# Rotary cross-attention block with layer norms and a quantised feed-forward

A Trainium2 kernel in raw Bass, and a series of changes to it. Each change is traced through the code, then its result is given.

The kernel first works through 2048 tokens in four pieces of 512: `pe` projects, `dve` multiplies by the rotary tables, `pool` subtracts and adds the products into `rot`, and each result is split into a float16 high part and a remainder in `hl`. `sp` stores these to `qk_scr` and `ksw_scr` and reads them back in chunks of 256 tokens as attention operands. Attention then runs over 16 tiles of 128 tokens as a pipeline of four steps per iteration, where `lagged` gives each engine an older tile for its later stages. The feed-forward weights are scaled, rounded and clipped between attention steps and used at the end. Counted semaphores order all work between engines and DMAs, and several buffers, such as `proj_or_probs`, serve more than one phase.

## The inputs

The reference program's inputs, by name, type and shape:

~~~text
x: float32 [32, 64, 256]
ctx_1024: float32 [32, 64, 128]
fside_BxSx2_0: float32 [32, 64, 2]
L0_xattn_Wq: float32 [256, 256]
L0_xattn_Wkv: float32 [128, 512]
L0_xattn_Wout: float32 [256, 256]
L0_xattn_bout: float32 [256]
L0_ffn_W1: float32 [1024, 256]
L0_ffn_b1: float32 [1024]
L0_ffn_W2: float32 [256, 1024]
L0_ffn_b2: float32 [256]
L0_ffn_s_act1: float32 [1]
L0_ffn_s_act2: float32 [1]
~~~

## The kernel

This version passes the check below. Parts that the changes do not touch are left out, as marked.

~~~python
import numpy as np
BATCH, SEQ, DIM, CTX = 32, 64, 256, 128
HEADS = 32
HD = DIM // HEADS
FFN = 1024
TOK = BATCH * SEQ
P = 128
TILES = TOK // P
GROUPS = 4
HG = HEADS // GROUPS
WIDE = 512
WT = WIDE // P
NWIDE = TOK // WIDE
CHUNK = 256
NCHUNK = TOK // CHUNK
KD = DIM // P
FT = FFN // P
HP = HEADS // 2
VC = HD + 1
AVN = 2 * 2 * VC
def _build(nc, t):
    import concourse.bass as bass
    from concourse import mybir
    f32, f16, bf16 = mybir.dt.float32, mybir.dt.float16, mybir.dt.bfloat16
    ALU = mybir.AluOpType
    ACT = mybir.ActivationFunctionType
    AX = mybir.AxisListType
    ReduceOp = bass.bass_isa.ReduceOp
    EPS = 1e-5
    ROUND = 1.5 * 2.0 ** 23
    SMIN, SMAX = -8.0, 7.0
    UMAX = 15.0
    QOFF = 128.0
    I32 = 2.0 ** 31
    FREQ = (1.0, float(np.float32(10000.0) ** np.float32(-0.5)))
    TWO_PI_HI = 6.28125
    TWO_PI_LO = float(2 * np.pi - 6.28125)
    PI_IN = 3.1415925
    SM_SCALE = float(1.0 / np.sqrt(HD).astype(np.float32))
    def sb(name, shape, dt=f32):
        return nc.alloc_sbuf_tensor(name, shape, dt)
    def sem(name):
        return nc.alloc_semaphore(name)
# ... lines 44 to 84 left out
    nmr = sb("nmr", [P, TILES])
    mhalf = sb("mhalf", [P, TILES])
    xln = xln_or_v[:, 0:WT * DIM].rearrange("p (n d) -> p n d", n=WT)
    xT = proj_or_probs[:, :].rearrange("p (k t) -> p k t", k=KD)
    prod = prod_or_out[:, :].rearrange("p (i t) -> p i t", i=4)
    rot = [rot_or_w[:, w * 2 * WIDE:(w + 1) * 2 * WIDE] for w in range(2)]
    v_hi = sb("v_hi", [P, TILES, DIM], f16)
    v_lo = sb("v_lo", [P, TILES, DIM], f16)
    qk = sb("qk", [P, 2, 2 * GROUPS, HG, CHUNK], f16)
    qst = sb("qst", [P, 2, GROUPS, CHUNK], f16)
    kst = sb("kst", [P, 2, GROUPS, CHUNK], f16)
    ksw = sb("ksw", [P, 2, GROUPS, CHUNK], f16)
    hl = [[b.rearrange("p (e a t) -> p e a t", a=2, e=2) for b in pair] for pair in (
        hl_buf,
        [b[:, :, :, :].rearrange("p b g t -> p (b g t)") for b in (kst, ksw)],
        [proj_or_probs[:, i * TOK:i * TOK + 2 * WIDE].bitcast(f16) for i in range(2)],
        hl_buf)]
    nmax = sb("nmax", [P, 2, HEADS])
    mrow = sb("mrow", [HEADS, 2, P], f16)
    mgrp = sb("mgrp", [P, 2, HG, P], f16)
    ones = sb("ones", [P, SEQ], f16)
    p32 = ctx_or_p32[:, :].rearrange("p (g n) -> p g n", g=GROUPS)
    p_hi, p_lo = (proj_or_probs[:, i * TOK:(i + 1) * TOK].bitcast(f16).rearrange("p (b n) -> p b n", b=2)
# ... lines 108 to 131 left out
    qk_scr = nc.dram_tensor("qk_scr", [2 * GROUPS, HG, 16, TOK], f16).ap()
    ksw_scr = nc.dram_tensor("ksw_scr", [GROUPS, P, TOK], f16).ap()
    ps = nc.alloc_psum_tensor("ps", [P, 8, 512], f32)
# ... lines 135 to 174 left out
    LD_MISC = 16 * 5
    STORES = 16 * 4
    MAX_LOADS, MAIN_LOADS = 16 * (HG + 1), 16 * (HG + 2)
    TAIL = TILES // 4
    TABLE_BANKS = (6, 7, 2, 3)
    PARTS2 = ((0, TILES - WT), (TILES - WT, TILES))
    def lagged(it, j, lag):
        if j >= lag:
            return None if isinstance(it, int) and it == TAIL else (it, j - lag)
        return None if isinstance(it, int) and it == 0 else (it - 1, j - lag + 4)
    with nc.Block() as block:
        @block.sync
        def _(sp):
            sp.dma_start(pos_sb[:, :, :], t["pos"].rearrange("(n p) c -> p n c", p=P)).then_inc(ld_pos, 16)
            sp.dma_start(x_sb[:, 0:WT, :], x_tiles[:, 0:WT, :]).then_inc(ld_x0, 16)
            sp.dma_start(ctxT[:, 0:WIDE], t["ctxT"][:, 0:WIDE]).then_inc(ld_ctx0, 16)
            sp.dma_start(wk[:, :], t["wk"]).then_inc(ld_wk, 16)
            sp.dma_start(x_sb[:, WT:TILES, :], x_tiles[:, WT:TILES, :]).then_inc(ld_x, 16)
            sp.dma_start(wq[:, :, :], t["wq"].rearrange("(k p) n -> p k n", p=P)).then_inc(ld_wq, 16)
            sp.dma_start(ctxT[:, WIDE:TOK], t["ctxT"][:, WIDE:TOK]).then_inc(ld_ctx, 16)
            sp.dma_start(w2f.rearrange("p (k n) -> p k n", k=FT),
                         t["w2"].rearrange("(k p) n -> p k n", p=P)).then_inc(ld_w2, 16)
            sp.dma_start(bout[:, :], t["bout"].rearrange("(a n) -> a n", a=1)).then_inc(ld_bout, 16)
            sp.dma_start(wo[:, :, :], t["wo"].rearrange("e p n -> p e n")).then_inc(ld_misc, 16)
            sp.dma_start(b1[:, :], t["b1"]).then_inc(ld_misc, 16)
# ... lines 200 to 203 left out
            def store_scratch(n):
                tok = slice(n * WIDE, (n + 1) * WIDE)
                for w in (1, 0):
                    sp.wait_ge(hi_ok[w], n + 1)
                    sp.wait_ge(lo_ok[w], n + 1)
                    sp.dma_start(qk_scr[w * GROUPS:(w + 1) * GROUPS].rearrange("g h (i x) t -> (g h i) x t", x=4)[:, :, tok],
                                 hl[n][w].rearrange("p e a t -> p (e a) t")).then_inc(scr_ok[n], 16)
                    if w:
                        for a in range(2):
                            sp.dma_start(ksw_scr.rearrange("g (r e a) t -> (g r) e a t", e=2, a=2)[:, :, 1 - a, tok],
                                         hl[n][1][:, :, a, :]).then_inc(scr_ok[n], 16)
            q_scr, k_scr = qk_scr[0:GROUPS], qk_scr[GROUPS:]
            def load_max_operands(tok0, b):
                tk = ds(tok0, CHUNK)
                for h in range(HG):
                    sp.dma_start(qk[16 * h:16 * h + 16, b, GROUPS:, h, :],
                                 k_scr[:, h].rearrange("g r t -> r g t")[:, :, tk]).then_inc(ld_max[b], 16)
                sp.dma_start(qst[:, b, :, :], q_scr.rearrange("g h r t -> (h r) g t")[:, :, tk]
                             ).then_inc(ld_max[b], 16)
            def load_main_operands(tok0, b):
                tk = ds(tok0, CHUNK)
                for h in range(HG):
                    sp.dma_start(qk[16 * h:16 * h + 16, b, 0:GROUPS, h, :],
                                 q_scr[:, h].rearrange("g r t -> r g t")[:, :, tk]).then_inc(ld_main[b], 16)
                sp.dma_start(kst[:, b, :, :], k_scr.rearrange("g h r t -> (h r) g t")[:, :, tk]
                             ).then_inc(ld_main[b], 16)
                sp.dma_start(ksw[:, b, :, :], ksw_scr.rearrange("g r t -> r g t")[:, :, tk]
                             ).then_inc(ld_main[b], 16)
            sp.wait_ge(bout_ok, 3)
            for i in range(3):
                sp.dma_start(bout_rows[i:i + 1, :], boutp[0:1, i, :]).then_inc(ld_rows, 16)
            store_scratch(0)
            store_scratch(1)
            sp.wait_ge(scr_ok[0], STORES)
            sp.wait_ge(zeros_ok, 4)
            load_max_operands(0, 0)
            sp.wait_ge(scr_ok[1], STORES)
            load_main_operands(0, 0)
            store_scratch(2)
            sp.wait_ge(prod_half, 4 * NWIDE)
            sp.dma_start(w1f.rearrange("p (k n) -> p k n", k=KD),
                         t["w1"].rearrange("(k p) n -> p k n", p=P)).then_inc(ld_wf, 16)
            store_scratch(3)
            def max_row(it, j):
                sp.wait_ge(m_sb, 4 * it + j + 1)
                sp.dma_start(mgrp[0:P:32, j % 2, :, :], mrow[:, j % 2, :]).then_inc(m_row, 16)
            def loads(it, last):
                max_row(it, 0)
                if isinstance(it, int) and it == 0:
                    load_max_operands(CHUNK, 1)
                load_main_operands(it * 4 * P + CHUNK, 1)
                max_row(it, 1)
                if not last:
                    load_max_operands(it * 4 * P + 2 * CHUNK, 0)
                max_row(it, 2)
                if not last:
                    load_main_operands(it * 4 * P + 2 * CHUNK, 0)
                max_row(it, 3)
                if not last:
                    load_max_operands(it * 4 * P + 3 * CHUNK, 1)
            loads(0, False)
            sp.wait_ge(scr_ok[2], STORES)
            sp.wait_ge(scr_ok[3], STORES)
            with sp.Fori(1, NCHUNK // 2 - 1) as it:
                loads(it, False)
# ... lines 269 to 275 left out
            for o in out_ok:
                sp.wait_ge(o, 16 * NWIDE // 2)
        @block.gpsimd
        def _(pool):
            pool.memset(mhalf[:, :], -0.5).then_inc(consts_ok, 1)
            pool.memset(neg128[:, :], -QOFF).then_inc(consts_ok, 1)
            pool.memset(ones3[:, :], 1.0).then_inc(consts_ok, 1)
            pool.memset(rnd[:, 0:1], ROUND).then_inc(consts_ok, 1)
            pool.memset(rnd[:, 1:2], -ROUND).then_inc(consts_ok, 1)
            pool.memset(ones[:, :], 1.0).then_inc(zeros_ok, 1)
            pool.memset(qk[:, 0, 0:GROUPS, :, :].bitcast(f32), 0.0).then_inc(zeros_ok, 1)
            def rstd1(part, first, last):
                pool.wait_ge(var_ok, part + 1)
                nc.gpsimd.tensor_tensor(rstd[:, first:last], ve[:, first:last], mhalf[:, first:last],
                                        ALU.pow).then_inc(rstd_ok, 1)
            def max_of_weights(i, count):
                pool.wait_ge(wm_ok, count)
                pool.wait_ge(rstd_ok, 2)
                nc.gpsimd.partition_all_reduce(wmaxa[:, i:i + 1], wmax[:, i:i + 1], P, ReduceOp.absmax
                                               ).then_inc(wma_ok, 1)
                pool.wait_ge(wma_ok, count)
            def rotate(n):
                for o, w in enumerate((1, 0)):
                    for h, op in enumerate((ALU.subtract, ALU.add)):
                        pool.wait_ge(prod_half, 4 * n + 2 * o + h + 1)
                        nc.gpsimd.tensor_tensor(rot[w][:, h * WIDE:(h + 1) * WIDE], prod[:, 2 * h, :],
                                                prod[:, 2 * h + 1, :], op).then_inc(rot_half, 1)
                pool.wait_ge(hi_ok[0], n + 1)
                nc.gpsimd.tensor_tensor(hl[n][0][:, :, 1, :], rot[0].rearrange("p (e t) -> p e t", e=2),
                                        hl[n][0][:, :, 0, :], ALU.subtract).then_inc(lo_ok[0], 1)
            pool.wait_ge(consts_ok, 5)
            rstd1(0, 0, WT)
            pool.memset(qk[:, 0, GROUPS:, :, :].bitcast(f32), 0.0).then_inc(zeros_ok, 1)
            pool.memset(qk[:, 1, :, :, :].bitcast(f32), 0.0).then_inc(zeros_ok, 1)
            rstd1(1, WT, TILES)
            max_of_weights(1, 1)
            for n in range(NWIDE - 1):
                rotate(n)
            pool.wait_ge(xT_ps, KD * NWIDE)
            pool.memset(xln_or_v[:, :], 0.0).then_inc(dch2, 1)
            rotate(3)
            pool.wait_ge(dch2, 1)
            pool.wait_ge(lo_ok[0], NWIDE)
            for b in range(2):
                v = vmov[64 * b:64 * b + 64, :, 0, :].rearrange("p u (h s e c) -> p u h s e c", s=2, e=2, c=VC)
                for u in range(2):
                    pool.memset(v[:, u, :, b, :, HD], 1.0).then_inc(dch2, 1)
            pool.wait_ge(dch2, 5)
            def low_part(it, ph):
                for g in range(GROUPS):
                    pool.wait_ge(exp_ok, GROUPS * (4 * it + ph) + g + 1)
                    cols = slice(512 * g, 512 * g + 512)
                    nc.gpsimd.tensor_tensor(p_lo[:, ph % 2, cols], p32[:, g, :], p_hi[:, ph % 2, cols],
                                            ALU.subtract).then_inc(plo_ok, 1)
            low_part(0, 0)
            low_part(0, 1)
            pool.wait_ge(plo_ok, 2 * GROUPS)
            max_of_weights(0, 2)
            low_part(0, 2)
            with pool.Fori(1, TAIL) as it:
                for j in range(4):
                    low_part(*lagged(it, j, 1))
            low_part(TAIL - 1, 3)
            for part, (first, last) in enumerate(PARTS2):
                pool.wait_ge(var2_ok, part + 1)
                nc.gpsimd.tensor_tensor(rstd[:, first:last], ve[:, first:last], mhalf[:, first:last],
                                        ALU.pow).then_inc(rstd2_ok, 1)
        @block.scalar
        def _(act):
            act.dma_start(ident[:, :], t["ident"]).then_inc(ld_id, 16)
            act.dma_start(sel[:, :], t["sel"]).then_inc(ld_id, 16)
            act.dma_start(wv[:, :], t["wv"]).then_inc(ld_wv, 16)
            act.wait_ge(consts_ok, 5)
            act.wait_ge(trig_arg, 1)
            nc.scalar.activation(trig[:, :], y8[:, :], ACT.Sin).then_inc(trig_ok, 1)
            def v_high(r):
                act.wait_ge(v_ps, r + 1)
                nc.scalar.activation(v_hi[:, r * WT:(r + 1) * WT, :].rearrange("p n d -> p (n d)"),
                                     ps[:, 6:8, :].rearrange("p b n -> p (b n)"), ACT.Copy).then_inc(vhi_ok, 1)
            def xT_copy(n):
                for k in range(KD):
                    act.wait_ge(xT_ps, KD * n + k + 1)
                    nc.scalar.activation(xT[:, k, ds(n * WIDE, WIDE)], ps[:, k, :], ACT.Copy).then_inc(xT_sb, 1)
            def norm1(n):
                if isinstance(n, int) and n < 2:
                    act.wait_ge(nmr_ok, n + 1)
                if not (isinstance(n, int) and n == 0):
                    act.wait_ge(xT_ps, KD * n)
                for i in range(WT):
                    ins = nc.scalar.activation(
                        xln[:, i, :], x_sb[:, ds(n * WT + i, 1), :].rearrange("p o d -> p (o d)"), ACT.Identity,
                        scale=rstd[:, ds(n * WT + i, 1)], bias=nmr[:, ds(n * WT + i, 1)])
                ins.then_inc(xln_ok, 1)
            def high_part(n, w):
                act.wait_ge(rot_half, 4 * n + 4 - 2 * w)
                if n == NWIDE - 1:
                    act.wait_ge(scr_ok[0], STORES)
                nc.scalar.activation(hl[n][w][:, :, 0, :], rot[w].rearrange("p (e t) -> p e t", e=2),
                                     ACT.Copy).then_inc(hi_ok[w], 1)
            norm1(0)
            xT_copy(0)
            act.wait_ge(trigT_ps, 1)
            nc.scalar.activation(trigT[:, :], ps[0:24, 2:4, :].bitcast(bf16).rearrange("p b n -> p (b n)"),
                                 ACT.Copy).then_inc(trigT_sb, 1)
            for i in range(8):
                act.wait_ge(tab_ps, i + 1)
                nc.scalar.activation(cs[:, i // 4, (i % 4) * WIDE:(i % 4 + 1) * WIDE],
                                     ps[:, TABLE_BANKS[i % 4], :], ACT.Copy).then_inc(tab_sb, 1)
            norm1(1)
            v_high(0)
            for n in range(NWIDE):
# ... lines 387 to 392 left out
                if n + 2 < NWIDE:
                    norm1(n + 2)
            def weight_scale(i):
                wf = (w1f, w2f[:, :])[i]
                act.wait_ge(isw_ok, 2 - i)
                nc.scalar.activation(wf, wf, ACT.Identity, scale=ISW[:, i:i + 1], bias=rnd[:, 0:1]).then_inc(wr_ok, 1)
            def weight_round(i):
                wf, q = ((w1f, w1q), (w2f[:, :], w2q))[i]
                act.wait_ge(wr_ok, 2 - i)
                for w in range(2):
                    act.wait_ge(lo_ok[w], NWIDE)
                nc.scalar.activation(q.rearrange("p k n -> p (k n)"), wf, ACT.Identity,
                                     bias=rnd[:, 1:2]).then_inc(wu_ok, 1)
            def exps(it, ph, gs):
                p = 4 * it + ph
                for g in gs:
                    act.wait_ge(st_ps, GROUPS * p + g + 1)
                    if not (isinstance(it, int) and p < 1):
                        act.wait_ge(plo_ok, GROUPS * (p - 1) + g + 1)
                    if isinstance(it, int) and p == 0 and g == 0:
                        act.wait_ge(scr_ok[2], STORES)
                    if not (isinstance(it, int) and p < 2):
                        act.wait_ge(av_ps, 2 * (p - 1))
                    src = ps[:, 2 + g % 2, :]
                    nc.scalar.activation(p32[:, g, :], src, ACT.Exp, scale=SM_SCALE)
                    nc.scalar.activation(p_hi[:, ph % 2, 512 * g:512 * g + 512], src, ACT.Exp,
                                         scale=SM_SCALE).then_inc(exp_ok, 1)
            def v_copy(it, j):
                if isinstance(it, int) and 4 * it + j < 1:
                    act.wait_ge(dch2, 5)
                    act.wait_ge(vlo_ok, NWIDE)
                if not (isinstance(it, int) and 4 * it + j < 2):
                    act.wait_ge(av_ps, 2 * (4 * it + j - 1))
# ... lines 426 to 433 left out
            def max_copy(it, ph):
                p = 4 * it + ph
                act.wait_ge(m_ps, p + 1)
                if not (isinstance(it, int) and p < 2):
                    act.wait_ge(m_row, 16 * (p - 1))
                nc.scalar.activation(mrow[:, ph % 2, :], ps[0:HEADS, 6, 256:384], ACT.Copy).then_inc(m_sb, 1)
            def oT_copy(it, ph):
                p = 4 * it + ph
                act.wait_ge(ot_ps, p + 1)
                if not (isinstance(it, int) and p < 1):
                    act.wait_ge(wo_ps, p)
                nc.scalar.activation(oT.rearrange("p e s q -> p s e q"),
                                     ps[:, 6, 0:256].rearrange("p (s e q) -> p s e q", s=2, e=2),
                                     ACT.Copy).then_inc(ot_sb, 1)
            def step(it, j):
                l, m, tail = lagged(it, j, 1), lagged(it, j, 3), isinstance(it, int) and it == TAIL
                if l:
                    v_copy(*l)
                    exps(*l, (0, 1))
                if m:
                    oT_copy(*m)
                if l:
                    exps(*l, (2,))
                if not tail:
                    max_copy(it, j)
                if l:
                    exps(*l, (3,))
                if isinstance(it, int) and it == 0:
                    if j == 0:
                        weight_scale(1)
                        weight_round(1)
                    if j == 3:
                        weight_scale(0)
                if tail and j == 0:
                    weight_round(0)
            for j in range(4):
                step(0, j)
            with act.Fori(1, TAIL) as it:
                for j in range(4):
                    step(it, j)
            for j in range(3):
                step(TAIL, j)
            def xqT_copy(n):
                act.wait_ge(xqT_ps, n + 1)
                if n:
                    act.wait_ge(h_ps, FT * n)
                nc.scalar.activation(xqT[:, :, :].rearrange("p k t -> p (k t)"), ps[:, 0, :].bitcast(bf16),
                                     ACT.Copy).then_inc(xqT_sb, 1)
            def hidden(n):
                for f in range(FT):
                    act.wait_ge(h_ps, FT * n + f + 1)
                    if f == 0 and n > 1:
                        act.wait_ge(y_ps, 2 * (n - 1))
                    nc.scalar.activation(hq[n % 2][:, f, :], ps[:, 1 + f % 4, :], ACT.Identity, scale=UA[:, 0:1],
                                         bias=b1u[:, f:f + 1]).then_inc(h_sb, 1)
# ... lines 489 to 495 left out
        def _(dve):
            V = nc.vector
            chain = [0]
            def link(ins):
                chain[0] += 1
                ins.then_inc(dch, 1)
                dve.wait_ge(dch, chain[0])
# ... lines 503 to 515 left out
            def row_stats(tile):
                V.bn_stats(bnst[:, ds(tile, 1), :].rearrange("p o s -> p (o s)"),
                           x_sb[:, ds(tile, 1), :].rearrange("p o d -> p (o d)")).then_inc(bn_ok, 1)
            def variance(part, first, last, rows, done):
                dve.wait_ge(bn_ok, rows)
                b, m, v = bnst[:, first:last, :], mv[:, first:last, :], ve[:, first:last]
                V.tensor_tensor(m[:, :, 1], b[:, :, 1], b[:, :, 4], ALU.subtract)
                V.tensor_tensor(m[:, :, 0], b[:, :, 1], b[:, :, 4], ALU.add)
                V.scalar_tensor_tensor(out=v, in0=b[:, :, 2], scalar=EPS * DIM, in1=b[:, :, 5],
                                       op0=ALU.add, op1=ALU.add).then_inc(ag_ok, 1)
                dve.wait_ge(ag_ok, 2 * part + 1)
                V.tensor_tensor(m[:, :, 1], m[:, :, 1], m[:, :, 1], ALU.mult)
                V.tensor_scalar(m[:, :, 0], m[:, :, 0], 0.5, None, ALU.mult)
                V.tensor_scalar(v, v, 1.0 / DIM, None, ALU.mult).then_inc(ag_ok, 1)
                dve.wait_ge(ag_ok, 2 * part + 2)
                V.scalar_tensor_tensor(out=v, in0=m[:, :, 1], scalar=0.25, in1=v,
                                       op0=ALU.mult, op1=ALU.add).then_inc(done, 1)
            def three_parts(row, parts, done):
                for i in range(3):
                    V.tensor_copy(parts[:, i, :], row).then_inc(done, 1)
                    dve.wait_ge(done, i + 1)
                    if i < 2:
                        link(V.tensor_tensor(row, row, parts[:, i, :], ALU.subtract))
            def mean_over_deviation(part, first, last):
                dve.wait_ge(rstd_ok, part + 1)
                V.scalar_tensor_tensor(out=nmr[:, first:last], in0=mv[:, first:last, 0], scalar=-1.0,
                                       in1=rstd[:, first:last], op0=ALU.mult, op1=ALU.mult).then_inc(nmr_ok, 1)
            def v_low(r):
                dve.wait_ge(vhi_ok, r + 1)
                V.tensor_tensor(v_lo[:, r * WT:(r + 1) * WT, :].rearrange("p n d -> p (n d)"),
                                ps[:, 6:8, :].rearrange("p b n -> p (b n)"),
                                v_hi[:, r * WT:(r + 1) * WT, :].rearrange("p n d -> p (n d)"),
                                ALU.subtract).then_inc(vlo_ok, 1)
            def k_low(n):
                dve.wait_ge(hi_ok[1], n + 1)
                V.tensor_tensor(hl[n][1][:, :, 1, :], rot[1].rearrange("p (e t) -> p e t", e=2),
                                hl[n][1][:, :, 0, :], ALU.subtract).then_inc(lo_ok[1], 1)
            def weight_max(i):
                dve.wait_ge((ld_wf, ld_w2)[i], 16)
                V.tensor_reduce(wmax[:, i:i + 1], (w1f, w2f[:, :])[i], AX.X, ALU.max,
                                apply_absolute_value=True).then_inc(wm_ok, 1)
            def weight_scale(i):
                dve.wait_ge(wma_ok, 2 - i)
                link(V.tensor_scalar(SW[:, i:i + 1], wmaxa[:, i:i + 1], 1.0 / SMAX, None, ALU.mult))
                V.reciprocal(ISW[:, i:i + 1], SW[:, i:i + 1]).then_inc(isw_ok, 1)
            def biases():
                dve.wait_ge(ld_misc, LD_MISC)
                V.reciprocal(IS12, s12[:, :])
                link(V.tensor_tensor(C12, s12[:, :], SW, ALU.mult))
                link(V.reciprocal(IC12, C12))
                V.tensor_tensor(UA[:, 0:1], C12[:, 0:1], IS12[:, 1:2], ALU.mult)
                V.tensor_scalar(b1i[:, :], b1[:, :], IC12[:, 0:1], -I32, ALU.mult, ALU.max)
                link(V.tensor_scalar(b2i[:, :], b2[:, :], IC12[0:1, 1:2], -I32, ALU.mult, ALU.max))
                V.tensor_scalar(b1i[:, :], b1i[:, :], I32, ROUND, ALU.min, ALU.add)
                link(V.tensor_scalar(b2i[:, :], b2i[:, :], I32, ROUND, ALU.min, ALU.add))
                V.tensor_scalar(b1i[:, :], b1i[:, :], ROUND, UA[:, 0:1], ALU.subtract, ALU.mult)
                link(V.tensor_scalar(b2i[:, :], b2i[:, :], ROUND, None, ALU.subtract))
                V.tensor_scalar(b1u[:, :], b1i[:, :], QOFF, None, ALU.add).then_inc(bu_ok, 1)
            def weight_clip(i):
                dve.wait_ge(wu_ok, 2 - i)
                q = (w1q, w2q)[i].rearrange("p k n -> p (k n)")
                V.tensor_scalar(q, q, SMIN, SMAX, ALU.max, ALU.min).then_inc(wq_ok, 1)
            def products(n, w):
                o = 1 - w
                if True:
                    dve.wait_ge(proj_ps[w], n + 1)
                    for h in range(2):
                        if not (isinstance(n, int) and n == 0 and o == 0):
                            dve.wait_ge(rot_half, 4 * n + 2 * o + h - 1)
                        for eo, trg in ((0, h), (1, 1 - h)):
                            ins = V.tensor_tensor(prod[:, 2 * h + eo, :], ps[:, 2 + 2 * w + eo, :],
                                                  cs[:, trg, ds(n * WIDE, WIDE)], ALU.mult)
                        ins.then_inc(prod_half, 1)
# ... lines 589 to 602 left out
            V.tensor_copy(ident16[:, :], ident[:, :]).then_inc(consts_ok, 1)
            dve.wait_ge(ld_x, 16)
            with dve.Fori(1, NWIDE) as n:
                for i in range(WT):
                    row_stats(n * WT + i)
            variance(1, WT, TILES, TILES, var_ok)
            mean_over_deviation(1, WT, TILES)
            weight_max(1)
            dve.wait_ge(ld_bout, 16)
            three_parts(bout[:, :], boutp, bout_ok)
            dve.wait_ge(tab_sb, 8)
            for n in range(NWIDE):
                products(n, 1)
                v_low(n)
                products(n, 0)
                k_low(n)
                if n == 0:
                    weight_scale(1)
            def reduces(it, ph, gs):
                p = 4 * it + ph
                for g in gs:
                    dve.wait_ge(s_ps, GROUPS * p + g + 1)
                    V.tensor_reduce(nmax[:, ph % 2, HG * g:HG * g + HG],
                                    ps[:, g % 2, :].rearrange("p (h k) -> p h k", k=SEQ), AX.X, ALU.max,
                                    negate=True).then_inc(s_red, 1)
            def normalise(it, ph):
                p = 4 * it + ph
                dve.wait_ge(av_ps, 2 * (p + 1))
                for e in range(2):
                    av = ps[64 * e:64 * e + 64, 4:6, 0:HP // 2 * AVN].rearrange(
                        "p b (h e c) -> p b h e c", e=2, c=VC)[:, :, :, e, :]
                    V.reciprocal(rden[64 * e:64 * e + 64, :].rearrange("p (b h) -> p b h", b=2),
                                 av[:, :, :, HD]).then_inc(rd_ok, 1)
                dve.wait_ge(rd_ok, 2 * (p + 1))
                if not (isinstance(it, int) and p < 1):
                    dve.wait_ge(ot_ps, p)
                for e in range(2):
                    for q in range(2):
                        av = ps[64 * e:64 * e + 64, 4:6, 0:HP // 2 * AVN].rearrange(
                            "p b (h s e c) -> p b h s e c", s=2, e=2, c=VC)[:, :, :, q, e, :]
                        rd = rden[64 * e:64 * e + 64, :].rearrange("p (b h s) -> p b h s", b=2, s=2)[:, :, :, q]
                        ins = V.tensor_tensor(
                            on[64 * e:64 * e + 64, q, :, :].rearrange("p (b h) d -> p b h d", b=2),
                            av[:, :, :, 0:HD], rd.unsqueeze(3).to_broadcast([64, 2, HP // 2, HD]), ALU.mult)
                ins.then_inc(on_ok, 1)
            def residual(it, ph):
                p = 4 * it + ph
                dve.wait_ge(wo_ps, p + 1)
                xt = x_sb[:, ds(p, 1), :].rearrange("p o d -> p (o d)")
                V.tensor_tensor(xt, ps[:, 7, 0:DIM], xt, ALU.add).then_inc(x1_ok, 1)
            def step(it, j):
                tail = isinstance(it, int) and it == TAIL
                if (m := lagged(it, j, 3)):
                    normalise(*m)
                if not tail:
                    reduces(it, j, (0, 1))
                if (l := lagged(it, j, 4)):
                    residual(*l)
                if not tail:
                    reduces(it, j, (2, 3))
                if isinstance(it, int) and it == 0:
                    if j == 1:
                        weight_max(0)
                    if j == 3:
                        weight_scale(0)
                        biases()
                if (m := lagged(it, j, 4)):
                    dve.wait_ge(x1_ok, 4 * m[0] + m[1] + 1)
                    row_stats(4 * m[0] + m[1])
                if isinstance(it, int) and it == TAIL:
                    after_tail_step(j)
            def norm2_factors(part):
                first, last = PARTS2[part]
                dve.wait_ge(rstd2_ok, part + 1)
                V.tensor_scalar(rs[:, first:last], rstd[:, first:last], IS12[:, 0:1], None, ALU.mult).then_inc(rs_ok, 1)
            def norm2(n):
                dve.wait_ge(rs_ok, 1 if n < NWIDE - 1 else 2)
                for i in range(WT):
                    tl = n * WT + i
                    ins = V.tensor_scalar(xq[:, i, :], x_sb[:, tl, :], mv[:, tl, 0:1], rs[:, tl:tl + 1],
                                          ALU.subtract, ALU.mult)
                ins.then_inc(xqa_ok, 1)
                if n:
                    dve.wait_ge(xqT_ps, n)
                dve.wait_ge(xqa_ok, n + 1)
                V.tensor_scalar(xq16[:, :, :], xq[:, :, :], ROUND, ROUND, ALU.add, ALU.subtract).then_inc(xqb_ok, 1)
                dve.wait_ge(xqb_ok, n + 1)
                V.tensor_scalar(xq16[:, :, :], xq16[:, :, :], SMIN, SMAX, ALU.max, ALU.min).then_inc(xq_ok, 1)
            def clip_hidden(n, fs):
                for f in fs:
                    dve.wait_ge(h_sb, FT * n + f + 2)
                    h = hq[n % 2][:, f:f + 2, :]
                    V.tensor_scalar(h, h, QOFF, QOFF + UMAX, ALU.max, ALU.min).then_inc(h_ok, 1)
            def finish(n, b):
                dve.wait_ge(y_ps, 2 * n + b + 1)
                if b == 0 and n > 1:
                    dve.wait_ge(out_ok[n % 2], 16 * (n // 2))
                V.scalar_tensor_tensor(
                    out=outt[:, n % 2, 2 * b:2 * b + 2, :].rearrange("p n d -> p (n d)"),
                    in0=ps[:, 5 + b, :], scalar=C12[:, 1:2],
                    in1=x_sb[:, n * WT + 2 * b:n * WT + 2 * b + 2, :].rearrange("p n d -> p (n d)"),
                    op0=ALU.mult, op1=ALU.add).then_inc(y_ok, 1)
            def constant_row():
                dve.wait_ge(r2_ps, 1)
                link(V.tensor_tensor(r2[:, :], ps[0:1, 7, 0:DIM], b2i[:, :], ALU.add))
                three_parts(r2[:, :], r2p, r2_ok)
            def after_tail_step(j):
                if j == 0:
                    weight_clip(1)
                    variance(2, *PARTS2[0], TILES + PARTS2[0][1], var2_ok)
                if j == 1:
                    norm2_factors(0)
                    norm2(0)
                if j == 2:
                    weight_clip(0)
                    norm2(1)
                if j == 3:
                    variance(3, *PARTS2[1], 2 * TILES, var2_ok)
                    constant_row()
                    norm2_factors(1)
            for j in range(4):
# ... lines 724 to 738 left out
        def _(pe):
            T = nc.tensor
            def v_round(r):
                if r:
                    pe.wait_ge(vhi_ok, r)
                    pe.wait_ge(vlo_ok, r)
                for i in range(WT):
                    tl = r * WT + i
                    ins = T.matmul(ps[:, 6 + i // 2, (i % 2) * DIM:(i % 2 + 1) * DIM],
                                   ctxT[:, tl * P:(tl + 1) * P], wv[:, :], start=True, stop=True)
                ins.then_inc(v_ps, 1)
# ... lines 750 to 764 left out
            def project_q(n):
                if n:
                    pe.wait_ge(prod_half, 4 * n)
                pe.wait_ge(xT_sb, KD * (n + 1))
                for eo in range(2):
                    for k in range(KD):
                        ins = T.matmul(ps[:, 2 + eo, :], wq[:, k, eo * P:(eo + 1) * P],
                                       xT[:, k, n * WIDE:(n + 1) * WIDE], start=(k == 0), stop=(k == KD - 1))
                ins.then_inc(proj_ps[0], 1)
# ... lines 774 to 784 left out
            pe.wait_ge(trigT_sb, 1)
            for i in range(8):
                if i >= 4:
                    pe.wait_ge(tab_sb, i - 3)
                T.matmul(ps[:, TABLE_BANKS[i % 4], :], sel16[:, (i // 4) * P:(i // 4 + 1) * P],
                         trigT[:, (i % 4) * WIDE:(i % 4 + 1) * WIDE], start=True, stop=True).then_inc(tab_ps, 1)
            pe.wait_ge(ld_wv, 16)
            pe.wait_ge(tab_sb, 6)
            v_round(0)
            pe.wait_ge(ld_wq, 16)
            pe.wait_ge(tab_sb, 8)
            project_q(0)
            pe.wait_ge(ld_ctx, 16)
            for n in range(1, NWIDE):
                project_k(n)
                x_transposes(n)
                v_round(n)
                project_q(n)
            def max_logits(it, ph, gs):
                p, b = 4 * it + ph, ph // 2
                if gs[0] == 0:
                    pe.wait_ge(ld_max[b], MAX_LOADS * (it + 1))
                for g in gs:
                    if not (isinstance(it, int) and GROUPS * p + g < 2):
                        pe.wait_ge(s_red, GROUPS * p + g - 1)
                    for s in range(2):
                        c = (ph % 2) * P + s * SEQ
                        ins = T.matmul(ps[64 * s:64 * s + 64, g % 2, :], qst[:, b, g, c:c + SEQ],
                                       qk[:, b, GROUPS + g, :, c:c + SEQ], start=True, stop=True)
                    ins.then_inc(s_ps, 1)
            def logits(it, ph, gs):
                p, b = 4 * it + ph, ph // 2
                if gs[0] == 0:
                    pe.wait_ge(ld_main[b], MAIN_LOADS * (it + 1))
                for g in gs:
                    if not (isinstance(it, int) and GROUPS * p + g < 2):
                        pe.wait_ge(exp_ok, GROUPS * p + g - 1)
                    for st, mo in ((kst, qk), (ksw, qk)):
                        for s in range(2):
                            c = (ph % 2) * P + s * SEQ
                            T.matmul(ps[64 * s:64 * s + 64, 2 + g % 2, :], st[:, b, g, c:c + SEQ],
                                     mo[:, b, g, :, c:c + SEQ], start=(st is kst), stop=False)
                if gs[0] == 0:
                    pe.wait_ge(m_row, 16 * (p + 1))
                for g in gs:
                    R = slice(32 * g, 32 * g + 1)
                    for s in range(2):
                        ins = T.matmul(ps[64 * s:64 * s + 64, 2 + g % 2, :], ones[R, :],
                                       mgrp[R, ph % 2, :, s * SEQ:s * SEQ + SEQ], start=False, stop=True)
                    ins.then_inc(st_ps, 1)
            def max_transpose(it, ph):
                p = 4 * it + ph
                pe.wait_ge(s_red, GROUPS * (p + 1))
                if not (isinstance(it, int) and p < 3):
                    pe.wait_ge(ot_sb, p - 2)
                T.transpose(ps[0:HEADS, 6, 256:384], nmax[:, ph % 2, :], ident[:, :]).then_inc(m_ps, 1)
            def attend(it, ph, half):
                p = 4 * it + ph
                if half == 0:
                    pe.wait_ge(vm_ok, p + 1)
                    if not (isinstance(it, int) and p < 1):
                        pe.wait_ge(on_ok, p)
                pe.wait_ge(plo_ok, GROUPS * p + 2 * half + 2)
                for hp in range(HP // 2 * half, HP // 2 * (half + 1)):
                    out = ps[:, 4 + hp // 8, (hp % 8) * AVN:(hp % 8 + 1) * AVN]
                    for i, (pr, part) in enumerate(((p_hi, 0), (p_hi, 1), (p_lo, 0))):
                        ins = T.matmul(out, pr[:, ph % 2, hp * P:(hp + 1) * P],
                                       vmov[:, ph % 2, part, hp * AVN:(hp + 1) * AVN],
                                       start=(i == 0), stop=(i == 2))
                    if hp % 8 == 7:
                        ins.then_inc(av_ps, 1)
            def o_transposes(it, ph, copied):
                p = 4 * it + ph
                pe.wait_ge(on_ok, p + 1)
                pe.wait_ge(m_sb, copied)
                if not (isinstance(it, int) and p < 1):
                    pe.wait_ge(ot_sb, p)
                for s in range(2):
                    ins = T.transpose(ps[:, 6, s * P:(s + 1) * P], on[:, s, :, :].rearrange("p h d -> p (h d)"), ident[:, :])
                ins.then_inc(ot_ps, 1)
            def out_project(it, ph):
                p = 4 * it + ph
                pe.wait_ge(ot_sb, p + 1)
                if isinstance(it, int) and p == 0:
                    pe.wait_ge(ld_misc, LD_MISC)
                    pe.wait_ge(ld_rows, 48)
                if not (isinstance(it, int) and p < 1):
                    pe.wait_ge(x1_ok, p)
                for e in range(2):
                    T.matmul(ps[:, 7, 0:DIM], oT[:, e, :, :].rearrange("p s q -> p (s q)"), wo[:, e, :],
                             start=(e == 0), stop=False)
                ins = T.matmul(ps[:, 7, 0:DIM], ones3[:, :], bout_rows[:, :], start=False, stop=True)
                ins.then_inc(wo_ps, 1)
            def step(it, j):
                tail = isinstance(it, int) and it == TAIL
                l, a, o, w = (lagged(it, j, lag) for lag in (1, 2, 3, 4))
                if not tail:
                    max_logits(it, j, (0, 1))
                if w:
                    out_project(*w)
                if a:
                    attend(*a, 0)
                if not tail:
                    max_logits(it, j, (2, 3))
                if l:
                    logits(*l, (0, 1))
                if o:
                    o_transposes(*o, TILES if tail else 4 * it + j)
                if a:
                    attend(*a, 1)
                if l:
                    logits(*l, (2,))
                    logits(*l, (3,))
                if not tail:
                    max_transpose(it, j)
            for j in range(4):
                step(0, j)
            with pe.Fori(1, TAIL) as it:
                for j in range(4):
                    step(it, j)
            def constant_row():
                pe.wait_ge(wq_ok, 1)
                pe.wait_ge(x1_ok, TILES)
                for f in range(FT):
                    ins = T.matmul(ps[0:1, 7, 0:DIM], neg128[:, :], w2q[:, f, :], start=(f == 0), stop=(f == FT - 1))
                ins.then_inc(r2_ps, 1)
# ... lines 911 to 958 left out
def kernel(**inputs):
# ... lines 960 to 989 left out
    for name, v in lay.items():
        v = np.ascontiguousarray(v)
        arrays[f"in_{name}"] = v
        t[name] = nc.dram_tensor(f"in_{name}", v.shape, _mybir.dt.from_np(v.dtype), kind="ExternalInput").ap()
    t["out"] = nc.dram_tensor("out_y", (TOK, DIM), _mybir.dt.float32, kind="ExternalOutput").ap()
# ... lines 995 to 998 left out
~~~

## The check

Each version is built for the chip and then run in the instruction-level simulator with its race detector on. The run must end, and the outputs must be finite and agree with the reference within bounds. A version can fail by a data race (a PSUM bank conflict among them), a semaphore race, a deadlock, NaN or inf, wrong values, a read of memory that it has not written, or a refusal by the build. The simulator fills memory that was never written with NaN and refuses most reads of bytes that still belong to an earlier tile.

## Change 1, to the kernel above

~~~diff
--- before.py
+++ after.py
@@ -88,17 +88,13 @@
     xT = proj_or_probs[:, :].rearrange("p (k t) -> p k t", k=KD)
     prod = prod_or_out[:, :].rearrange("p (i t) -> p i t", i=4)
     rot = [rot_or_w[:, w * 2 * WIDE:(w + 1) * 2 * WIDE] for w in range(2)]
+    hl = [b[:, :].rearrange("p (e a t) -> p e a t", a=2, e=2) for b in hl_buf]
     v_hi = sb("v_hi", [P, TILES, DIM], f16)
     v_lo = sb("v_lo", [P, TILES, DIM], f16)
     qk = sb("qk", [P, 2, 2 * GROUPS, HG, CHUNK], f16)
     qst = sb("qst", [P, 2, GROUPS, CHUNK], f16)
     kst = sb("kst", [P, 2, GROUPS, CHUNK], f16)
     ksw = sb("ksw", [P, 2, GROUPS, CHUNK], f16)
-    hl = [[b.rearrange("p (e a t) -> p e a t", a=2, e=2) for b in pair] for pair in (
-        hl_buf,
-        [b[:, :, :, :].rearrange("p b g t -> p (b g t)") for b in (kst, ksw)],
-        [proj_or_probs[:, i * TOK:i * TOK + 2 * WIDE].bitcast(f16) for i in range(2)],
-        hl_buf)]
     nmax = sb("nmax", [P, 2, HEADS])
     mrow = sb("mrow", [HEADS, 2, P], f16)
     mgrp = sb("mgrp", [P, 2, HG, P], f16)
@@ -207,11 +203,11 @@
                     sp.wait_ge(hi_ok[w], n + 1)
                     sp.wait_ge(lo_ok[w], n + 1)
                     sp.dma_start(qk_scr[w * GROUPS:(w + 1) * GROUPS].rearrange("g h (i x) t -> (g h i) x t", x=4)[:, :, tok],
-                                 hl[n][w].rearrange("p e a t -> p (e a) t")).then_inc(scr_ok[n], 16)
+                                 hl[w].rearrange("p e a t -> p (e a) t")).then_inc(scr_ok[n], 16)
                     if w:
                         for a in range(2):
                             sp.dma_start(ksw_scr.rearrange("g (r e a) t -> (g r) e a t", e=2, a=2)[:, :, 1 - a, tok],
-                                         hl[n][1][:, :, a, :]).then_inc(scr_ok[n], 16)
+                                         hl[1][:, :, a, :]).then_inc(scr_ok[n], 16)
             q_scr, k_scr = qk_scr[0:GROUPS], qk_scr[GROUPS:]
             def load_max_operands(tok0, b):
                 tk = ds(tok0, CHUNK)
@@ -237,7 +233,6 @@
             sp.wait_ge(scr_ok[0], STORES)
             sp.wait_ge(zeros_ok, 4)
             load_max_operands(0, 0)
-            sp.wait_ge(scr_ok[1], STORES)
             load_main_operands(0, 0)
             store_scratch(2)
             sp.wait_ge(prod_half, 4 * NWIDE)
@@ -254,6 +249,8 @@
                 load_main_operands(it * 4 * P + CHUNK, 1)
                 max_row(it, 1)
                 if not last:
+                    if isinstance(it, int):
+                        sp.wait_ge(scr_ok[1], STORES)
                     load_max_operands(it * 4 * P + 2 * CHUNK, 0)
                 max_row(it, 2)
                 if not last:
@@ -301,8 +298,8 @@
                         nc.gpsimd.tensor_tensor(rot[w][:, h * WIDE:(h + 1) * WIDE], prod[:, 2 * h, :],
                                                 prod[:, 2 * h + 1, :], op).then_inc(rot_half, 1)
                 pool.wait_ge(hi_ok[0], n + 1)
-                nc.gpsimd.tensor_tensor(hl[n][0][:, :, 1, :], rot[0].rearrange("p (e t) -> p e t", e=2),
-                                        hl[n][0][:, :, 0, :], ALU.subtract).then_inc(lo_ok[0], 1)
+                nc.gpsimd.tensor_tensor(hl[0][:, :, 1, :], rot[0].rearrange("p (e t) -> p e t", e=2),
+                                        hl[0][:, :, 0, :], ALU.subtract).then_inc(lo_ok[0], 1)
             pool.wait_ge(consts_ok, 5)
             rstd1(0, 0, WT)
             pool.memset(qk[:, 0, GROUPS:, :, :].bitcast(f32), 0.0).then_inc(zeros_ok, 1)
@@ -328,10 +325,10 @@
                     nc.gpsimd.tensor_tensor(p_lo[:, ph % 2, cols], p32[:, g, :], p_hi[:, ph % 2, cols],
                                             ALU.subtract).then_inc(plo_ok, 1)
             low_part(0, 0)
-            low_part(0, 1)
-            pool.wait_ge(plo_ok, 2 * GROUPS)
+            pool.wait_ge(plo_ok, 4)
             max_of_weights(0, 2)
-            low_part(0, 2)
+            for j in (1, 2):
+                low_part(0, j)
             with pool.Fori(1, TAIL) as it:
                 for j in range(4):
                     low_part(*lagged(it, j, 1))
@@ -367,11 +364,12 @@
                         scale=rstd[:, ds(n * WT + i, 1)], bias=nmr[:, ds(n * WT + i, 1)])
                 ins.then_inc(xln_ok, 1)
             def high_part(n, w):
-                act.wait_ge(rot_half, 4 * n + 4 - 2 * w)
-                if n == NWIDE - 1:
-                    act.wait_ge(scr_ok[0], STORES)
-                nc.scalar.activation(hl[n][w][:, :, 0, :], rot[w].rearrange("p (e t) -> p e t", e=2),
-                                     ACT.Copy).then_inc(hi_ok[w], 1)
+                if True:
+                    act.wait_ge(rot_half, 4 * n + 4 - 2 * w)
+                    if not (isinstance(n, int) and n == 0):
+                        act.wait_ge(scr_ok[n - 1], STORES)
+                    nc.scalar.activation(hl[w][:, :, 0, :], rot[w].rearrange("p (e t) -> p e t", e=2),
+                                         ACT.Copy).then_inc(hi_ok[w], 1)
             norm1(0)
             xT_copy(0)
             act.wait_ge(trigT_ps, 1)
@@ -548,8 +546,8 @@
                                 ALU.subtract).then_inc(vlo_ok, 1)
             def k_low(n):
                 dve.wait_ge(hi_ok[1], n + 1)
-                V.tensor_tensor(hl[n][1][:, :, 1, :], rot[1].rearrange("p (e t) -> p e t", e=2),
-                                hl[n][1][:, :, 0, :], ALU.subtract).then_inc(lo_ok[1], 1)
+                V.tensor_tensor(hl[1][:, :, 1, :], rot[1].rearrange("p (e t) -> p e t", e=2),
+                                hl[1][:, :, 0, :], ALU.subtract).then_inc(lo_ok[1], 1)
             def weight_max(i):
                 dve.wait_ge((ld_wf, ld_w2)[i], 16)
                 V.tensor_reduce(wmax[:, i:i + 1], (w1f, w2f[:, :])[i], AX.X, ALU.max,
@@ -661,10 +659,11 @@
                 if not tail:
                     reduces(it, j, (2, 3))
                 if isinstance(it, int) and it == 0:
+                    if j == 0:
+                        weight_max(0)
                     if j == 1:
-                        weight_max(0)
-                    if j == 3:
                         weight_scale(0)
+                    if j == 2:
                         biases()
                 if (m := lagged(it, j, 4)):
                     dve.wait_ge(x1_ok, 4 * m[0] + m[1] + 1)
@@ -709,12 +708,12 @@
             def after_tail_step(j):
                 if j == 0:
                     weight_clip(1)
+                    weight_clip(0)
                     variance(2, *PARTS2[0], TILES + PARTS2[0][1], var2_ok)
                 if j == 1:
                     norm2_factors(0)
                     norm2(0)
                 if j == 2:
-                    weight_clip(0)
                     norm2(1)
                 if j == 3:
                     variance(3, *PARTS2[1], 2 * TILES, var2_ok)
~~~

The change reuses the one `hl_buf` pair for every `n`, waits on `scr_ok[n - 1]` in `high_part`, moves the `scr_ok[1]` wait into `loads`, and reorders the weight steps on `pool` and `dve`. Two things are to be checked: whether every store from `hl` finishes before `high_part` overwrites it, and whether `wma_ok` and `wu_ok` reach the counts `dve` awaits at its new positions without a cycle.

`store_scratch(n)` issues four DMAs that read `hl`, one from `hl[0]` and three from `hl[1]`. Each adds 16 to `scr_ok[n]`, so `STORES` = 64 means all four are done. `high_part(n, w)` waits for `scr_ok[n - 1]` at 64 before it writes half 0. `rotate` and `k_low` write half 1 after `hi_ok[w]` reaches n + 1, so they inherit that order. The first load past token 511 is `load_max_operands(it * 4 * P + 2 * CHUNK, 0)`, and the moved `scr_ok[1]` wait stands directly before it.

In step 1 `weight_scale(0)` on `dve` waits for `wma_ok` at 2. The eight `reduces` of tiles 0 and 1 precede it, so `max_transpose(0, 1)`, `max_copy(0, 1)` and the last of `exps` for tile 0 can run. Then `exp_ok` is 4, `low_part(0, 0)` ends, and `wm_ok` is already 2 from step 0.

`wu_ok` reaches 2 at `weight_round(0)` in `act`'s `step(TAIL, 0)`, behind `oT_copy` of tile 13 and the `exps` of tile 15. The latest count that these need from `dve` is `on_ok` at 14, which `normalise` raises at the head of `dve`'s same step, ahead of `weight_clip(0)`.

Verdict: it passes the check.

Result: the version passed the check.

## Change 2, to the kernel above

~~~diff
--- before.py
+++ after.py
@@ -571,6 +571,10 @@
                 V.tensor_scalar(b1i[:, :], b1i[:, :], ROUND, UA[:, 0:1], ALU.subtract, ALU.mult)
                 link(V.tensor_scalar(b2i[:, :], b2i[:, :], ROUND, None, ALU.subtract))
                 V.tensor_scalar(b1u[:, :], b1i[:, :], QOFF, None, ALU.add).then_inc(bu_ok, 1)
+            def weight_round():
+                link(V.tensor_scalar(w1f, w1f, ISW[:, 0:1], ROUND, ALU.mult, ALU.add))
+                V.tensor_scalar(w1q.rearrange("p k n -> p (k n)"), w1f, ROUND, SMIN, ALU.subtract, ALU.max
+                                ).then_inc(wu_ok, 1)
             def weight_clip(i):
                 dve.wait_ge(wu_ok, 2 - i)
                 q = (w1q, w2q)[i].rearrange("p k n -> p (k n)")
@@ -606,17 +610,20 @@
                 for i in range(WT):
                     row_stats(n * WT + i)
             variance(1, WT, TILES, TILES, var_ok)
-            mean_over_deviation(1, WT, TILES)
-            weight_max(1)
-            dve.wait_ge(ld_bout, 16)
-            three_parts(bout[:, :], boutp, bout_ok)
             dve.wait_ge(tab_sb, 8)
             for n in range(NWIDE):
                 products(n, 1)
+                if n == 0:
+                    mean_over_deviation(1, WT, TILES)
                 v_low(n)
+                if n == 1:
+                    weight_max(1)
+                if n == 3:
+                    dve.wait_ge(ld_bout, 16)
+                    three_parts(bout[:, :], boutp, bout_ok)
                 products(n, 0)
                 k_low(n)
-                if n == 0:
+                if n == 2:
                     weight_scale(1)
             def reduces(it, ph, gs):
                 p = 4 * it + ph
@@ -654,6 +661,9 @@
                 tail = isinstance(it, int) and it == TAIL
                 if (m := lagged(it, j, 3)):
                     normalise(*m)
+                if tail and j == 1:
+                    norm2_factors(0)
+                    norm2(0)
                 if not tail:
                     reduces(it, j, (0, 1))
                 if (l := lagged(it, j, 4)):
@@ -663,6 +673,8 @@
                 if isinstance(it, int) and it == 0:
                     if j == 1:
                         weight_max(0)
+                    if j == 2:
+                        weight_clip(1)
                     if j == 3:
                         weight_scale(0)
                         biases()
~~~

The change moves `mean_over_deviation`, `weight_max(1)` and `three_parts` into the `products` loop, moves `weight_scale(1)` from pass n = 0 of that loop to n = 2, defines a `dve` `weight_round`, and adds calls of `norm2_factors(0)`, `norm2(0)` and `weight_clip(1)`. Two things are to be checked: whether `max_of_weights(1, 1)`, ahead of `rotate(0)`, gets `wm_ok` before `dve` needs `rot_half`, and whether waits on `xqa_ok`, `xq_ok` and `wq_ok` match the calls now made.

`max_of_weights(1, 1)` stands on `pool` ahead of the loop over `rotate(n)` and waits for `wm_ok` at 1. The first `weight_max` on `dve` is now `weight_max(1)` under `if n == 1`. In pass n = 0, `products(0, 1)` has o = 0, so its guard skips the `rot_half` wait, and `mean_over_deviation(1, WT, TILES)` is served by `rstd1(1, WT, TILES)`, which `pool` runs first. Then `products(0, 0)` has o = 1 and waits at h = 0 for `rot_half` at 0 + 2 + 0 - 1 = 1.

The circle closes: `dve` waits for the first `rot_half` of `rotate(0)`; `rotate(0)` is behind `pool`'s wait for `wm_ok` at 1; that increment is in pass n = 1 on `dve`, behind `products(0, 0)`. Both counters stay at 0.

At the second place, `norm2(0)` is called in `step(TAIL, 1)` and again in `after_tail_step(1)`. `xqa_ok` is then 2 before `norm2(1)` adds its own increment, so its wait for 2 no longer covers its write of `xq`. `wq_ok` also gets three increments. This second fault lies after the loop that `dve` never leaves.

Verdict: it deadlocks.

Result: the version deadlocked.

~~~text
DeadlockException: Deadlock detected!
simulate(): machine quiescent with 22 timeline(s) still parked — deadlock:
  core 0 I-1338: parked on SemWait { wait: SyncWait { sync_type: semaphore, id: 137, ant_name: Some("rot_half"), wait_mode: sem_ge_imm, wait_value: Some(1), wait_reg: None }, receive_overhead_ns: 7 }
  core 0 I-1339: parked on DeviceAcquire { device: Engine { engine: DVE, component: WAIT_STAGE }, role: OTHER, parts: DeviceParts { mask: 65535, mode: 0 } }
  core 0 I-1341: parked on DeviceAcquire { device: Engine { engine: DVE, component: WAIT_STAGE }, role: OTHER, parts: DeviceParts { mask: 65535, mode: 0 } }
  core 0 I-1342: parked on DeviceAcquire { device: Engine { engine: DVE, component: WAIT_STAGE }, role: OTHER, parts: DeviceParts { mask: 65535, mode: 0 } }
[cut]
~~~

## Change 3, on top of change 1

~~~diff
--- before.py
+++ after.py
@@ -239,13 +239,12 @@
             sp.dma_start(w1f.rearrange("p (k n) -> p k n", k=KD),
                          t["w1"].rearrange("(k p) n -> p k n", p=P)).then_inc(ld_wf, 16)
             store_scratch(3)
+            load_max_operands(CHUNK, 1)
             def max_row(it, j):
                 sp.wait_ge(m_sb, 4 * it + j + 1)
                 sp.dma_start(mgrp[0:P:32, j % 2, :, :], mrow[:, j % 2, :]).then_inc(m_row, 16)
             def loads(it, last):
                 max_row(it, 0)
-                if isinstance(it, int) and it == 0:
-                    load_max_operands(CHUNK, 1)
                 load_main_operands(it * 4 * P + CHUNK, 1)
                 max_row(it, 1)
                 if not last:
@@ -407,8 +406,6 @@
                     act.wait_ge(st_ps, GROUPS * p + g + 1)
                     if not (isinstance(it, int) and p < 1):
                         act.wait_ge(plo_ok, GROUPS * (p - 1) + g + 1)
-                    if isinstance(it, int) and p == 0 and g == 0:
-                        act.wait_ge(scr_ok[2], STORES)
                     if not (isinstance(it, int) and p < 2):
                         act.wait_ge(av_ps, 2 * (p - 1))
                     src = ps[:, 2 + g % 2, :]
@@ -460,10 +457,10 @@
                     if j == 0:
                         weight_scale(1)
                         weight_round(1)
+                    if j == 2:
+                        weight_scale(0)
                     if j == 3:
-                        weight_scale(0)
-                if tail and j == 0:
-                    weight_round(0)
+                        weight_round(0)
             for j in range(4):
                 step(0, j)
             with act.Fori(1, TAIL) as it:
~~~

The change issues `load_max_operands(CHUNK, 1)` before `loads`, drops the `scr_ok[2]` wait in `exps`, and moves `weight_scale(0)` and `weight_round(0)` on `act` to steps 2 and 3 of the first iteration. Two things are to be checked: whether every earlier use of `proj_or_probs` is over when `exps` first writes `p_hi`, and whether the scratch rows and zeroed `qk[:, 1]` are ready when `load_max_operands(CHUNK, 1)` is issued.

The version it starts from builds `hl` over `hl_buf`, so `store_scratch(2)` no longer reads `proj_or_probs`. The earlier tenant is `xT`, filled by `xT_copy` on `act` and read by the matmuls of `project_q`. `exps(0, 0, (0, 1))` waits for `st_ps` at 1, raised by a matmul of `logits` that `pe` issues after `project_q(3)`. The Trainium skill's page "TensorE: Matmul & The Clock Gate" states that matmuls start and complete in program order, so the reads of `xT` are over before the first `p_hi` write.

`load_max_operands(CHUNK, 1)` reads tokens 256 to 511, all inside the 512 tokens of `store_scratch(0)`. Earlier in its program `sp` waits for `scr_ok[0]` at 64 and `zeros_ok` at 4. The four memsets that raise `zeros_ok` include `qk[:, 1, :, :, :]`, so both sources of order are behind the call. Its first reader, `max_logits(0, 2, (0, 1))`, waits for `ld_max[1]` at 144, which is nine DMAs of 16.

The moved `weight_scale(0)` on `act` in step 2 waits for `isw_ok` at 2, which `dve` raises in step 1, and `weight_round(0)` follows in step 3.

Verdict: it passes the check.

Result: the version passed the check.

## Change 4, on top of change 3

~~~diff
--- before.py
+++ after.py
@@ -239,12 +239,13 @@
             sp.dma_start(w1f.rearrange("p (k n) -> p k n", k=KD),
                          t["w1"].rearrange("(k p) n -> p k n", p=P)).then_inc(ld_wf, 16)
             store_scratch(3)
-            load_max_operands(CHUNK, 1)
             def max_row(it, j):
                 sp.wait_ge(m_sb, 4 * it + j + 1)
                 sp.dma_start(mgrp[0:P:32, j % 2, :, :], mrow[:, j % 2, :]).then_inc(m_row, 16)
             def loads(it, last):
                 max_row(it, 0)
+                if isinstance(it, int) and it == 0:
+                    load_max_operands(CHUNK, 1)
                 load_main_operands(it * 4 * P + CHUNK, 1)
                 max_row(it, 1)
                 if not last:
~~~

The change moves the single call `load_max_operands(CHUNK, 1)` from before `loads` to inside it, after `max_row(0, 0)` and only for the integer iteration 0. Two things are to be checked: whether `m_sb` reaches 1 without `pe` first needing `ld_max[1]`, and whether `ld_max[1]` counts exactly one load of `qk[:, 1]` and `qst[:, 1]` for each wait in `max_logits`.

`max_row(0, 0)` waits for `m_sb` at 1, raised by `max_copy(0, 0)` after `m_ps` reaches 1. `max_transpose(0, 0)` raises that at the end of `pe`'s `step(0, 0)`, needing `s_red` at 4. In that step `max_logits` has ph = 0, so b = ph // 2 = 0 and it waits on `ld_max[0]`, loaded by `load_max_operands(0, 0)` long before. `dve`'s four `reduces` come ahead of `weight_max(0)`. Tile 1 also has b = 0, so `pe` first asks for `ld_max[1]` in step 2, and `sp` has passed `max_row(0, 0)` by then.

One load is eight DMAs for `qk` and one for `qst`, 9 × 16 = 144 = `MAX_LOADS`. `max_logits` waits for 144 × (it + 1), once for tile 2 and once for tile 3 with the same value. The moved call supplies it = 0. The last call in `loads` supplies the next iteration: `loads(0, False)` gives 288, and the `Fori` passes 1 and 2 give 432 and 576. There `it` is no Python integer, so the guard emits nothing.

Each reload of buffer 1 follows `max_row(it, 3)`, whose `m_sb` comes after the matmuls of tile 3 have been reduced.

Verdict: it passes the check.

Result: the version passed the check.
